# Reordered start-up for the first two image pairs, double-buffered group moments, and finer waits between the operand copies and the convolution

A Trainium2 kernel in raw Bass, reviewed for correctness before it was run.

## The reference

~~~python
import numpy as np
import jax
import jax.numpy as jnp
def _softmax(x, axis=-1):
    return jax.nn.softmax(x, axis=axis)
def _gelu(x):
    return jax.nn.gelu(x, approximate=True)
def _silu(x):
    return jax.nn.silu(x)
def _sigmoid(x):
    return jax.nn.sigmoid(x)
def _layernorm(x, axis=-1, eps=1e-05):
    m = jnp.mean(x, axis=axis, keepdims=True)
    v = jnp.var(x, axis=axis, keepdims=True)
    return (x - m) / jnp.sqrt(v + eps)
def _scatter_add(tgt, idx, src, axis=0):
    return tgt.at[idx].add(src)
def _segment_sum(src, seg, n):
    return jax.ops.segment_sum(src, seg, n)
kernel_name = 'mk_conv_preact_d1_conv_nchw256_r4_735293'
def setup_inputs(seed: int=0):
    np.random.seed(seed)
    _w = jnp.asarray
    def _rec_inputs():
        import jax
        import jax.numpy as jnp
        _gk = jax.random.key(seed)
        x = -0.0002091 + 1 * jax.random.normal(jax.random.fold_in(_gk, 1), (32, 64, 56, 56), jnp.float32)
        return x
    x = _rec_inputs()
    def _L0_conv_setup():
        import jax, jax.numpy as jnp
        import numpy as np
        B, CIN, COUT, H, W, K, KH, KW = (32, 64, 64, 56, 56, 4, 3, 3)
        STRIDE, PAD = ((1, 1), [(1, 1), (1, 1)])
        key = jax.random.key(seed)
        ks = jax.random.split(key, 8)
        s_w = 1.0 / np.sqrt(CIN * KH * KW)
        return {'x': jax.random.normal(ks[0], (B, CIN, H, W), jnp.float32), 'weight': jax.random.normal(ks[1], (K, COUT, CIN, KH, KW), jnp.float32) * s_w, 'bias': jax.random.normal(ks[2], (K, COUT), jnp.float32) * s_w, 'fc1_w': jax.random.normal(ks[3], (K, CIN), jnp.float32) / np.sqrt(CIN), 'fc1_b': jax.random.normal(ks[4], (K,), jnp.float32) * 0.01, 'fc2_w': jax.random.normal(ks[5], (K, K), jnp.float32) / np.sqrt(K), 'fc2_b': jax.random.normal(ks[6], (K,), jnp.float32) * 0.01}
    _L0_conv_all = _L0_conv_setup()
    _L0_conv_in = {k: v for k, v in _L0_conv_all.items() if k in ('weight', 'bias', 'fc1_w', 'fc1_b', 'fc2_w', 'fc2_b')}
    del _L0_conv_all
    return {'x': x, 'L0_conv_weight': _L0_conv_in['weight'], 'L0_conv_bias': _L0_conv_in['bias'], 'L0_conv_fc1_w': _L0_conv_in['fc1_w'], 'L0_conv_fc1_b': _L0_conv_in['fc1_b'], 'L0_conv_fc2_w': _L0_conv_in['fc2_w'], 'L0_conv_fc2_b': _L0_conv_in['fc2_b']}
def reference(x, L0_conv_weight, L0_conv_bias, L0_conv_fc1_w, L0_conv_fc1_b, L0_conv_fc2_w, L0_conv_fc2_b):
    import jax
    import jax.numpy as jnp
    def _L0_conv_ref(x, weight, bias, fc1_w, fc1_b, fc2_w, fc2_b):
        import jax, jax.numpy as jnp
        import numpy as np
        B, CIN, COUT, H, W, K, KH, KW = (32, 64, 64, 56, 56, 4, 3, 3)
        STRIDE, PAD = ((1, 1), [(1, 1), (1, 1)])
        pooled = x.mean(axis=(2, 3))
        a = jax.nn.relu(jnp.einsum('bc,kc->bk', pooled, fc1_w) + fc1_b)
        att = jax.nn.softmax(jnp.einsum('bk,jk->bj', a, fc2_w) + fc2_b, axis=1)
        agg_w = jnp.einsum('bk,koihw->boihw', att, weight)
        agg_b = att @ bias
        def conv_one(xi, wi):
            return jax.lax.conv_general_dilated(xi[None], wi, window_strides=STRIDE, padding=PAD, dimension_numbers=('NCHW', 'OIHW', 'NCHW'))[0]
        out = jax.vmap(conv_one)(x, agg_w)
        return out + agg_b[:, :, None, None]
    def _gn(v, G=32, eps=1e-05):
        B_, C_, H_, W_ = v.shape
        g = v.reshape(B_, G, C_ // G, H_, W_)
        m = jnp.mean(g, axis=(2, 3, 4), keepdims=True)
        s = jnp.var(g, axis=(2, 3, 4), keepdims=True)
        return ((g - m) / jnp.sqrt(s + eps)).reshape(v.shape)
    def _ln_c(v, eps=1e-06):
        m = jnp.mean(v, axis=1, keepdims=True)
        s = jnp.var(v, axis=1, keepdims=True)
        return (v - m) / jnp.sqrt(s + eps)
    def _ln_t(v, eps=1e-05):
        m = jnp.mean(v, axis=-1, keepdims=True)
        s = jnp.var(v, axis=-1, keepdims=True)
        return (v - m) / jnp.sqrt(s + eps)
    def _to_tokens(v):
        B_, C_, H_, W_ = v.shape
        return v.reshape(B_, C_, H_ * W_).transpose(0, 2, 1)
    def _from_tokens(t, like):
        B_, C_, H_, W_ = like.shape
        return t.transpose(0, 2, 1).reshape(B_, C_, H_, W_)
    x = x + _L0_conv_ref(_gn(x), L0_conv_weight, L0_conv_bias, L0_conv_fc1_w, L0_conv_fc1_b, L0_conv_fc2_w, L0_conv_fc2_b)
    return x
_drawn_inputs = setup_inputs
def setup_inputs(seed=0):
    import zlib
    import numpy as np
    out = dict(_drawn_inputs(seed))
    spreads = {}
    factors = {'L0_conv_bias': 3.014,
     'L0_conv_fc1_w': 8.0,
     'L0_conv_fc1_b': 8.0,
     'L0_conv_fc2_w': 8.0,
     'L0_conv_fc2_b': 8.0}
    for name, (base, spread) in spreads.items():
        noise = np.random.default_rng([zlib.crc32(name.encode()), seed]).standard_normal(out[name].shape)
        drawn = base * np.exp(spread * noise) if base else spread * noise
        out[name] = jnp.asarray(drawn.astype(out[name].dtype))
    for name, factor in factors.items():
        out[name] = (out[name] * factor).astype(out[name].dtype)
    return out
~~~

## The kernel before

This version passed the check below.

~~~python
import concourse.bass as bass
from concourse import mybir
from concourse.alu_op_type import AluOpType as ALU
from contextlib import ExitStack
B, C, H, W, K, TAPS = 32, 64, 56, 56, 4, 9
PAIRS = B // 2
P = 2 * C
PIX = H * W
PW = W + 2
PAD = (H + 2) * PW
ROWS = 8
GROUPS = H // ROWS
GN = ROWS * W
TOP = 4 * GN
TAP_ORDER = (0, 1, 2, 6, 8, 3, 4, 5, 7)
CENTRE = TAP_ORDER.index(4)
LO_TAPS = 5
XSCALE = 512.0
WLIMIT = 32000.0
EPS = 1e-5
FC1, BIAS, B1, FC2, B2 = 0, K, 2 * K, 3 * K, 3 * K + K * K
SMALL = B2 + K
W_SEM = 16 * 8
H_SEM = 16 * 4
L_SEM = 16 * 2
O_SEM = 16 * 2
def dynamic_conv(nc, x, w_t, small, out):
    fp32, fp16 = mybir.dt.float32, mybir.dt.float16
    ACT, AX = mybir.ActivationFunctionType, mybir.AxisListType
    x_d = x.rearrange("(p i) c h w -> p (i c) (h w)", i=2)
    out_d = out.rearrange("(p i) c h w -> p (i c) (h w)", i=2)
    ctx = ExitStack()
    with ctx:
        def sb(name, shape, dt=fp32):
            return ctx.enter_context(nc.sbuf_tensor(name, shape, dt))
        def sem(name):
            return ctx.enter_context(nc.semaphore(name))
        x_sb = [sb(f"x{i}", [P, PIX]) for i in range(2)]
        o_sb = [sb(f"o{i}", [P, PIX]) for i in range(2)]
        xh = sb("xh", [P, PAD], fp16)
        xl = sb("xl", [P, PAD], fp16)
        LOW, BELOW, RIGHT = range(3)
        mov = [[sb(f"mov{i}{m}", [P, 3, PAD], fp16) for m in range(2)] for i in range(2)]
        w_sb = sb("w_sb", [P, K, TAPS * C])
        mix = sb("mix", [P, TAPS * C])
        wh = sb("wh", [P, TAPS * C], fp16)
        wl = sb("wl", [P, TAPS * C], fp16)
        st_hi = [[sb(f"st_hi{i}{m}", [P, TAPS * C], fp16) for m in range(2)] for i in range(2)]
        st_lo = [[sb(f"st_lo{i}{m}", [P, LO_TAPS * C], fp16) for m in range(2)] for i in range(2)]
        small_sb = sb("small_sb", [P, SMALL])
        group = sb("group", [P, P])
        image = sb("image", [P, P])
        ones = sb("ones", [P, P])
        eye = sb("eye", [P, C])
        CONSTS = (EPS, -0.5, 1.5, XSCALE, -XSCALE)
        consts = sb("consts", [P, len(CONSTS)])
        warm = sb("warm", [P, 1])
        wpart = sb("wpart", [P, 1])
        wmax = sb("wmax", [P, 1])
        stats = sb("stats", [P, GROUPS, 6])
        mv = sb("mv", [P, 2])
        gm = sb("gm", [P, 2])
        dev = sb("dev", [P, 1])
        dev2 = sb("dev2", [P, 1])
        gvar = sb("gvar", [P, 1])
        pooled = sb("pooled", [P, 1])
        noff = sb("noff", [P, 1])
        var = sb("var", [P, 1])
        root = sb("root", [P, 1])
        newton = sb("newton", [P, 4])
        rstd = sb("rstd", [P, 1])
        sums = sb("sums", [P, K + 1])
        hid = sb("hid", [P, K])
        prod = sb("prod", [P, K, K])
        logit = sb("logit", [P, K])
        logit_b = sb("logit_b", [P, K])
        nmax = sb("nmax", [P, 1])
        ex = sb("ex", [P, K])
        exsum = sb("exsum", [P, 1])
        rsum = sb("rsum", [P, 1])
        bprod = sb("bprod", [P, K])
        bsum = sb("bsum", [P, 1])
        wrange = sb("wrange", [P, 1])
        wrecip = sb("wrecip", [P, 1])
        att = [sb(f"att{i}", [P, K]) for i in range(2)]
        std = [sb(f"std{i}", [P, 1]) for i in range(2)]
        xsc = [sb(f"xsc{i}", [P, 1]) for i in range(2)]
        xof = [sb(f"xof{i}", [P, 1]) for i in range(2)]
        wsc = [sb(f"wsc{i}", [P, 1]) for i in range(2)]
        par = [sb(f"par{i}", [P, 2]) for i in range(2)]
        out_par = [sb(f"out_par{i}", [P, 2]) for i in range(2)]
        acc = [ctx.enter_context(nc.psum_tensor(f"acc{t}", [P, 512], fp32)) for t in range(GROUPS)]
        tiny = ctx.enter_context(nc.psum_tensor("tiny", [P, 512], fp32))
        s_const = sem("s_const")
        s_sel = sem("s_sel")
        s_warm = sem("s_warm")
        s_zero = sem("s_zero")
        s_wpart = sem("s_wpart")
        s_wmax = sem("s_wmax")
        x_top = [sem(f"x_top{i}") for i in range(2)]
        x_bot = [sem(f"x_bot{i}") for i in range(2)]
        dch = sem("dch")
        s_mv = sem("s_mv")
        s_gm = sem("s_gm")
        s_gcopy = sem("s_gcopy")
        pch = sem("pch")
        s_norm = sem("s_norm")
        s_sums = sem("s_sums")
        s_fc1 = sem("s_fc1")
        s_logit = sem("s_logit")
        s_exp = sem("s_exp")
        s_par = sem("s_par")
        s_part = sem("s_part")
        s_mix = sem("s_mix")
        s_wh = sem("s_wh")
        s_wl = sem("s_wl")
        s_xn = sem("s_xn")
        s_xh = sem("s_xh")
        s_xl = sem("s_xl")
        s_same = sem("s_same")
        w_in = [sem(f"w_in{i}") for i in range(2)]
        h_in = [sem(f"h_in{i}") for i in range(2)]
        l_in = [sem(f"l_in{i}") for i in range(2)]
        s_conv = sem("s_conv")
        s_outp = sem("s_outp")
        s_res = sem("s_res")
        stored = [sem(f"stored{i}") for i in range(2)]
        def const(value):
            n = CONSTS.index(value)
            return consts[:, n:n + 1]
        def plane(t):
            return t.rearrange("p (r c) -> p r c", c=PW)
        def inner(t, half):
            r0 = half * H // 2
            return plane(t)[:, 1 + r0:1 + r0 + H // 2, 1:1 + W]
        def rows_of(t, half):
            return t.rearrange("p (r c) -> p r c", c=W)[:, half * H // 2:(half + 1) * H // 2, :]
        halves = (slice(0, C), slice(C, P))
        block = ctx.enter_context(nc.Block())
        @block.sync
        def _(sp):
            def load(p, i):
                sp.dma_start(x_sb[i][:, 0:TOP], x_d[p, :, 0:TOP]).then_inc(x_top[i], 16)
                sp.dma_start(x_sb[i][:, TOP:PIX], x_d[p, :, TOP:PIX]).then_inc(x_bot[i], 16)
            def spread_weights(p, i):
                sp.wait_ge(s_wh, p + 1)
                for m in range(2):
                    for half in halves:
                        sp.dma_start(st_hi[i][m][half, :], wh[halves[m], :]).then_inc(w_in[i], 16)
                sp.wait_ge(s_wl, p + 1)
                for m in range(2):
                    own, other = halves[m], halves[1 - m]
                    sp.dma_start(st_lo[i][m][own, :], wl[own, 0:LO_TAPS * C]).then_inc(w_in[i], 16)
                    sp.dma_start(st_lo[i][m][other, 0:(LO_TAPS - 1) * C],
                                 wl[own, LO_TAPS * C:TAPS * C]).then_inc(w_in[i], 16)
            def spread_high(p, i, free):
                sp.wait_ge(s_xh, 2 * (p + 1))
                if free:
                    sp.wait_ge(s_conv, GROUPS * (p - 1))
                for kind, shift in ((BELOW, PW), (RIGHT, 1)):
                    for m in range(2):
                        own, other = halves[m], halves[1 - m]
                        sp.dma_start(mov[i][m][other, kind, 0:PAD - shift],
                                     xh[own, shift:PAD]).then_inc(h_in[i], 16)
            def spread_low(p, i):
                sp.wait_ge(s_xl, 2 * (p + 1))
                for m in range(2):
                    own, other = halves[m], halves[1 - m]
                    sp.dma_start(mov[i][m][other, LOW, :], xl[own, :]).then_inc(l_in[i], 16)
            def store_top(p, i):
                sp.wait_ge(s_res, GROUPS * p + TOP // GN)
                sp.dma_start(out_d[p, :, 0:TOP], o_sb[i][:, 0:TOP]).then_inc(stored[i], 16)
            def store_bottom(p, i):
                sp.wait_ge(s_res, GROUPS * (p + 1))
                sp.dma_start(out_d[p, :, TOP:PIX], o_sb[i][:, TOP:PIX]).then_inc(stored[i], 16)
            def step(p, i, more, free=True):
                spread_high(p, i, free)
                spread_low(p, i)
                if more:
                    load(p + 2, i)
                spread_weights(p, i)
                store_top(p - 1, 1 - i)
                store_bottom(p - 1, 1 - i)
            sp.dma_start(x_sb[0][:, 0:TOP], x_d[0, :, 0:TOP]).then_inc(x_top[0], 16)
            sp.dma_start(x_sb[0][:, TOP:PIX], x_d[0, :, TOP:PIX]).then_inc(x_bot[0], 16)
            sp.dma_start(small_sb[:], small).then_inc(s_const, 16)
            for half in halves:
                sp.dma_start(w_sb[half, :, :], w_t).then_inc(s_const, 16)
            load(1, 1)
            spread_high(0, 0, free=False)
            spread_low(0, 0)
            spread_weights(0, 0)
            load(2, 0)
            step(1, 1, True, free=False)
            with sp.Fori(1, PAIRS // 2 - 1) as q:
                step(2 * q, 0, True)
                step(2 * q + 1, 1, True)
            step(PAIRS - 2, 0, False)
            step(PAIRS - 1, 1, False)
            store_top(PAIRS - 1, 1)
            for t in range(TOP // GN, GROUPS):
                sp.wait_ge(s_res, GROUPS * (PAIRS - 1) + t + 1)
                bank = slice(t * GN, (t + 1) * GN)
                sp.dma_start(out_d[PAIRS - 1, :, bank], o_sb[1][:, bank]).then_inc(stored[1], 16)
            sp.wait_ge(stored[0], O_SEM * PAIRS // 2)
            sp.wait_ge(stored[1], O_SEM * PAIRS // 2 + 16 * (GROUPS - 1 - TOP // GN))
        @block.gpsimd
        def _(pool):
            nc.gpsimd.memset(group[:], 0.5)
            nc.gpsimd.memset(image[:], 1.0)
            nc.gpsimd.memset(ones[:], 1.0)
            nc.gpsimd.memset(eye[:], 0.0)
            for n, value in enumerate(CONSTS):
                last = nc.gpsimd.memset(consts[:, n:n + 1], value)
            last.then_inc(s_sel, 1)
            pool.wait_ge(s_sel, 1)
            pairs_of = group[:].rearrange("k (g j) -> k g j", j=2)
            nc.gpsimd.affine_select(out=pairs_of, in_=pairs_of, compare_op=ALU.is_ge, fill=0.0, base=0,
                                    pattern=[[-2, P // 2], [0, 2]], channel_multiplier=1).then_inc(s_sel, 1)
            pool.wait_ge(s_sel, 2)
            nc.gpsimd.affine_select(out=pairs_of, in_=pairs_of, compare_op=ALU.is_ge, fill=0.0, base=1,
                                    pattern=[[2, P // 2], [0, 2]], channel_multiplier=-1).then_inc(s_sel, 1)
            low = image[:, 0:C]
            nc.gpsimd.affine_select(out=low, in_=low, compare_op=ALU.is_ge, fill=0.0, base=C - 1,
                                    pattern=[[0, C]], channel_multiplier=-1)
            high = image[:, C:P]
            nc.gpsimd.affine_select(out=high, in_=high, compare_op=ALU.is_ge, fill=0.0, base=-C,
                                    pattern=[[0, C]], channel_multiplier=1)
            nc.gpsimd.affine_select(out=eye[:], in_=eye[:], compare_op=ALU.not_equal, fill=1.0, base=0,
                                    pattern=[[-1, C]], channel_multiplier=1).then_inc(s_sel, 1)
            pool.wait_ge(s_sel, 4)
            nc.gpsimd.affine_select(out=eye[:], in_=eye[:], compare_op=ALU.not_equal, fill=1.0, base=-C,
                                    pattern=[[-1, C]], channel_multiplier=1).then_inc(s_sel, 1)
            pool.wait_ge(s_wpart, 1)
            nc.gpsimd.partition_all_reduce(wmax[:], wpart[:], P, bass.bass_isa.ReduceOp.max).then_inc(s_wmax, 1)
            CHAIN = 12
            def link(n, ins):
                ins.then_inc(pch, 1)
                pool.wait_ge(pch, n)
            def group_stats(p, i):
                n = CHAIN * p
                tt = nc.gpsimd.tensor_tensor
                pool.wait_ge(s_gcopy, p + 1)
                link(n + 1, tt(dev[:], mv[:, 0:1], gm[:, 0:1], ALU.subtract))
                link(n + 2, tt(dev2[:], dev[:], dev[:], ALU.mult))
                link(n + 3, tt(gvar[:], dev2[:], gm[:, 1:2], ALU.add))
                link(n + 4, tt(var[:], gvar[:], const(EPS), ALU.add))
                link(n + 5, tt(root[:], var[:], const(-0.5), ALU.pow))
                link(n + 6, tt(newton[:, 0:1], root[:], root[:], ALU.mult))
                link(n + 7, tt(newton[:, 1:2], newton[:, 0:1], var[:], ALU.mult))
                link(n + 8, tt(newton[:, 2:3], newton[:, 1:2], const(-0.5), ALU.mult))
                link(n + 9, tt(newton[:, 3:4], newton[:, 2:3], const(1.5), ALU.add))
                link(n + 10, tt(rstd[:], root[:], newton[:, 3:4], ALU.mult))
                tt(std[i][:], var[:], rstd[:], ALU.mult)
                tt(sums[:, K:K + 1], var[:], rstd[:], ALU.mult)
                tt(xsc[i][:], rstd[:], const(XSCALE), ALU.mult)
                link(n + 11, tt(pooled[:], dev[:], rstd[:], ALU.mult))
                tt(sums[:, 0:K], small_sb[:, FC1:FC1 + K], pooled[:].to_broadcast([P, K]),
                   ALU.mult).then_inc(s_sums, 1)
                link(n + 12, tt(noff[:], gm[:, 0:1], const(-XSCALE), ALU.mult))
                tt(xof[i][:], noff[:], rstd[:], ALU.mult).then_inc(s_norm, 1)
            pool.wait_ge(s_const, 16 * 3)
            with pool.Fori(0, PAIRS // 2) as q:
                group_stats(2 * q, 0)
                group_stats(2 * q + 1, 1)
        @block.vector
        def _(dve):
            LINKS = 11
            def link(n, ins):
                ins.then_inc(dch, 1)
                dve.wait_ge(dch, n)
            def channel_stats(p, i, nth):
                n = LINKS * p
                for t in range(GROUPS):
                    if t == 0:
                        dve.wait_ge(x_top[i], 16 * nth)
                    if t == TOP // GN:
                        dve.wait_ge(x_bot[i], 16 * nth)
                    last = nc.vector.bn_stats(stats[:, t, :], x_sb[i][:, t * GN:(t + 1) * GN])
                link(n + 1, last)
            def channel_moments():
                nc.vector.bn_aggr(mv[:], stats[:]).then_inc(s_mv, 1)
            def logits(p, i):
                n = LINKS * p
                dve.wait_ge(s_fc1, p + 1)
                nc.vector.tensor_scalar(wrange[:], tiny[:, 2 + K:3 + K], wmax[:], None, ALU.add)
                link(n + 2, nc.vector.tensor_tensor(hid[:], tiny[:, 2:2 + K], small_sb[:, B1:B1 + K], ALU.add))
                fc2 = small_sb[:, FC2:FC2 + K * K].rearrange("p (j k) -> p j k", k=K)
                link(n + 3, nc.vector.scalar_tensor_tensor(
                    out=prod[:], in0=hid[:].unsqueeze(1).to_broadcast([P, K, K]), scalar=0.0, in1=fc2,
                    op0=ALU.max, op1=ALU.mult))
                link(n + 4, nc.vector.tensor_reduce(logit[:], prod[:], AX.X, ALU.add))
                link(n + 5, nc.vector.tensor_tensor(logit_b[:], logit[:], small_sb[:, B2:B2 + K], ALU.add))
                nc.vector.tensor_reduce(nmax[:], logit_b[:], AX.X, ALU.max, negate=True).then_inc(s_logit, 1)
                link(n + 6, nc.vector.reciprocal(wrecip[:], wrange[:]))
                nc.vector.tensor_scalar(wsc[i][:], wrecip[:], WLIMIT, None, ALU.mult)
                nc.vector.tensor_scalar(par[i][:, 0:1], wrange[:], 1.0 / (WLIMIT * XSCALE), None, ALU.mult)
            def softmax(p, i):
                n = LINKS * p
                dve.wait_ge(s_exp, p + 1)
                link(n + 7, nc.vector.tensor_reduce(exsum[:], ex[:], AX.X, ALU.add))
                link(n + 8, nc.vector.reciprocal(rsum[:], exsum[:]))
                link(n + 9, nc.vector.tensor_scalar(att[i][:], ex[:], rsum[:], None, ALU.mult))
                link(n + 10, nc.vector.tensor_tensor(bprod[:], att[i][:], small_sb[:, BIAS:BIAS + K], ALU.mult))
                link(n + 11, nc.vector.tensor_reduce(bsum[:], bprod[:], AX.X, ALU.add))
                nc.vector.tensor_tensor(par[i][:, 1:2], bsum[:], gm[:, 0:1], ALU.add).then_inc(s_par, 1)
            def mixture(p, i):
                for k in range(K):
                    share = dict(out=mix[:], in0=w_sb[:, k, :])
                    if k == 0:
                        last = nc.vector.tensor_scalar(**share, scalar1=att[i][:, 0:1], scalar2=None, op0=ALU.mult)
                    else:
                        last = nc.vector.scalar_tensor_tensor(**share, scalar=att[i][:, k:k + 1], in1=mix[:],
                                                              op0=ALU.mult, op1=ALU.add)
                    last.then_inc(s_part, 1)
                    dve.wait_ge(s_part, K * p + k + 1)
                centre = mix[:, CENTRE * C:(CENTRE + 1) * C]
                nc.vector.scalar_tensor_tensor(out=centre, in0=eye[:], scalar=std[i][:], in1=centre,
                                               op0=ALU.mult, op1=ALU.add).then_inc(s_mix, 1)
            def low_weights(p, i, before):
                dve.wait_ge(s_wh, p + 1)
                if before is not None:
                    dve.wait_ge(w_in[1 - i], W_SEM * before)
                nc.vector.scalar_tensor_tensor(out=wl[:], in0=mix[:], scalar=wsc[i][:], in1=wh[:],
                                               op0=ALU.mult, op1=ALU.subtract).then_inc(s_wl, 1)
            def low_inputs(p, i, before):
                if before is not None:
                    dve.wait_ge(l_in[1 - i], L_SEM * before)
                for half in range(2):
                    dve.wait_ge(s_xh, 2 * p + half + 1)
                    nc.vector.tensor_tensor(inner(xl, half), rows_of(x_sb[i], half),
                                            inner(xh, half), ALU.subtract).then_inc(s_xl, 1)
            def keep_params(p, i, free):
                dve.wait_ge(s_par, p + 1)
                if free:
                    dve.wait_ge(s_res, GROUPS * (p - 1))
                nc.vector.tensor_copy(out_par[i][:], par[i][:]).then_inc(s_outp, 1)
            def copy_high(p, i, m, free):
                if free:
                    dve.wait_ge(s_conv, GROUPS * (p - 1))
                own = halves[m]
                for kind in (LOW, BELOW, RIGHT):
                    last = nc.vector.tensor_copy(mov[i][m][own, kind, :].bitcast(fp32), xh[own, :].bitcast(fp32))
                last.then_inc(s_same, 1)
            def step(p, i, nth, before, free=True, more=True):
                if more:
                    channel_stats(p + 1, 1 - i, nth)
                keep_params(p, i, free)
                if more:
                    channel_moments()
                mixture(p, i)
                low_inputs(p, i, before)
                copy_high(p, i, 0, free)
                low_weights(p, i, before)
                if more:
                    logits(p + 1, 1 - i)
                copy_high(p, i, 1, free)
                if more:
                    softmax(p + 1, 1 - i)
            nc.vector.memset(warm[:], 0.0).then_inc(s_warm, 1)
            nc.vector.memset(xh[:].bitcast(fp32), 0.0)
            nc.vector.memset(xl[:].bitcast(fp32), 0.0)
            for i in range(2):
                for m in range(2):
                    last = nc.vector.memset(st_lo[i][m][halves[1 - m], (LO_TAPS - 1) * C:LO_TAPS * C], 0.0)
            last.then_inc(s_zero, 1)
            channel_stats(0, 0, 1)
            channel_moments()
            dve.wait_ge(s_const, 16 * 3)
            nc.vector.tensor_reduce(wpart[:], w_sb[:], AX.XY, ALU.max,
                                    apply_absolute_value=True).then_inc(s_wpart, 1)
            dve.wait_ge(s_wmax, 1)
            logits(0, 0)
            softmax(0, 0)
            keep_params(0, 0, False)
            mixture(0, 0)
            low_inputs(0, 0, None)
            copy_high(0, 0, 0, False)
            copy_high(0, 0, 1, False)
            low_weights(0, 0, None)
            channel_stats(1, 1, 1)
            channel_moments()
            logits(1, 1)
            softmax(1, 1)
            step(1, 1, 2, 1, free=False)
            with dve.Fori(1, PAIRS // 2 - 1) as q:
                step(2 * q, 0, q + 1, q)
                step(2 * q + 1, 1, q + 2, q + 1)
            step(PAIRS - 2, 0, PAIRS // 2, PAIRS // 2 - 1)
            step(PAIRS - 1, 1, None, PAIRS // 2, more=False)
        @block.scalar
        def _(act):
            def normalise(p, i):
                act.wait_ge(s_norm, p + 1)
                for half in range(2):
                    v = rows_of(x_sb[i], half)
                    nc.scalar.activation(v, v, ACT.Identity, bias=xof[i][:], scale=xsc[i][:]).then_inc(s_xn, 1)
            def high_weights(p, i, before):
                act.wait_ge(s_mix, p + 1)
                if before is not None:
                    act.wait_ge(w_in[1 - i], W_SEM * before)
                nc.scalar.activation(wh[:], mix[:], ACT.Copy, scale=wsc[i][:]).then_inc(s_wh, 1)
            def high_inputs(p, i, before):
                if before is not None:
                    act.wait_ge(s_same, 2 * p)
                    act.wait_ge(h_in[1 - i], H_SEM * before)
                for half in range(2):
                    act.wait_ge(s_xn, 2 * p + half + 1)
                    nc.scalar.activation(inner(xh, half), rows_of(x_sb[i], half), ACT.Copy).then_inc(s_xh, 1)
            def group_copy(p):
                act.wait_ge(s_gm, p + 1)
                nc.scalar.activation(gm[:], tiny[:, 0:2], ACT.Copy).then_inc(s_gcopy, 1)
            def exponentials(p):
                act.wait_ge(s_logit, p + 1)
                nc.scalar.activation(ex[:], logit_b[:], ACT.Exp, bias=nmax[:]).then_inc(s_exp, 1)
            def results(p, i, t, before):
                if t == 0:
                    act.wait_ge(s_outp, p + 1)
                    if before is not None:
                        act.wait_ge(stored[i], O_SEM * before)
                act.wait_ge(s_conv, GROUPS * p + t + 1)
                nc.scalar.activation(o_sb[i][:, t * GN:(t + 1) * GN], acc[t][:, 0:GN], ACT.Identity,
                                     bias=out_par[i][:, 1:2], scale=out_par[i][:, 0:1]).then_inc(s_res, 1)
            def step(p, i, before, res_before=None, more=True):
                def out(*banks):
                    for t in banks:
                        results(p - 1, 1 - i, t, res_before)
                out(0)
                if more:
                    group_copy(p + 1)
                high_weights(p, i, before)
                out(1, 2)
                if more:
                    normalise(p + 1, 1 - i)
                out(3)
                if more:
                    exponentials(p + 1)
                out(4, 5)
                if more:
                    high_inputs(p + 1, 1 - i, before + 1 if i == 0 else before)
                out(6)
            act.wait_ge(s_warm, 1)
            nc.scalar.activation(warm[:], warm[:], ACT.Exp)
            act.wait_ge(s_zero, 1)
            group_copy(0)
            normalise(0, 0)
            exponentials(0)
            high_inputs(0, 0, None)
            high_weights(0, 0, None)
            group_copy(1)
            normalise(1, 1)
            exponentials(1)
            high_inputs(1, 1, 1)
            step(1, 1, 1)
            step(2, 0, 1)
            with act.Fori(1, PAIRS // 2 - 1) as q:
                step(2 * q + 1, 1, q + 1, q)
                step(2 * q + 2, 0, q + 1, q)
            step(PAIRS - 1, 1, PAIRS // 2, PAIRS // 2 - 1, more=False)
            for t in range(GROUPS):
                results(PAIRS - 1, 1, t, PAIRS // 2 - 1)
        @block.tensor
        def _(pe):
            def group_means(p):
                pe.wait_ge(s_mv, p + 1)
                nc.tensor.matmul(tiny[:, 0:2], group[:], mv[:], start=True, stop=True).then_inc(s_gm, 1)
            def image_sums(p):
                pe.wait_ge(s_sums, p + 1)
                nc.tensor.matmul(tiny[:, 2:3 + K], image[:], sums[:], start=True, stop=True).then_inc(s_fc1, 1)
            def convolve(p, i, t, free):
                if free:
                    pe.wait_ge(s_res, GROUPS * (p - 1) + t + 1)
                blocks = [(st_hi, n, LOW, tap // 3, tap % 3) for n, tap in enumerate(TAP_ORDER)]
                blocks += [(st_lo, n, BELOW, 0, n) for n in range(3)]
                blocks += [(st_lo, 3, RIGHT, 2, 0), (st_lo, 4, LOW, 2, 2)]
                for n, (st, slot, kind, kh, kw) in enumerate(blocks):
                    for m in range(2):
                        r0 = t * ROWS + kh
                        last = nc.tensor.matmul(acc[t][halves[m], 0:GN], st[i][m][:, slot * C:(slot + 1) * C],
                                                plane(mov[i][m][:, kind, :])[:, r0:r0 + ROWS, kw:kw + W],
                                                start=n == 0, stop=n == len(blocks) - 1)
                last.then_inc(s_conv, 1)
            def step(p, i, nth, free=True, visits=((1, group_means, 2), (3, image_sums, 2))):
                pe.wait_ge(w_in[i], W_SEM * nth)
                pe.wait_ge(h_in[i], H_SEM * nth)
                pe.wait_ge(l_in[i], L_SEM * nth)
                pe.wait_ge(s_same, 2 * (p + 1))
                for t in range(GROUPS):
                    convolve(p, i, t, free)
                    for bank, sums_of, ahead in visits:
                        if t == bank:
                            sums_of(p + ahead)
            pe.wait_ge(s_sel, 5)
            group_means(0)
            image_sums(0)
            step(0, 0, 1, free=False, visits=((0, group_means, 1), (2, image_sums, 1),
                                              (5, group_means, 2), (6, image_sums, 2)))
            step(1, 1, 1)
            with pe.Fori(1, PAIRS // 2 - 1) as q:
                step(2 * q, 0, q + 1)
                step(2 * q + 1, 1, q + 1)
            step(PAIRS - 2, 0, PAIRS // 2, visits=())
            step(PAIRS - 1, 1, PAIRS // 2, visits=())
def kernel(x, L0_conv_weight, L0_conv_bias, L0_conv_fc1_w, L0_conv_fc1_b, L0_conv_fc2_w, L0_conv_fc2_b):
    import numpy as np
    import concourse.bacc as bacc
    from concourse.bass_utils import run_bass_kernel_spmd
    w = np.asarray(L0_conv_weight).reshape(K, C, C, TAPS)[..., list(TAP_ORDER)]
    arrays = {
        "x": np.ascontiguousarray(x),
        "w_t": np.ascontiguousarray(w.transpose(2, 0, 3, 1).reshape(C, K, TAPS * C)),
        "small": np.ascontiguousarray(np.concatenate([
            np.tile(np.asarray(L0_conv_fc1_w).T, (2, 1)),
            np.tile(np.asarray(L0_conv_bias).T, (2, 1)),
            np.tile(np.asarray(L0_conv_fc1_b)[None], (P, 1)),
            np.tile(np.asarray(L0_conv_fc2_w).reshape(1, K * K), (P, 1)),
            np.tile(np.asarray(L0_conv_fc2_b)[None], (P, 1)),
        ], axis=1)),
    }
    nc = bacc.Bacc("TRN2", target_bir_lowering=False, num_devices=1)
    ins = [nc.dram_tensor(n, a.shape, mybir.dt.from_np(a.dtype), kind="ExternalInput").ap()
           for n, a in arrays.items()]
    out = nc.dram_tensor("out", (B, C, H, W), mybir.dt.float32, kind="ExternalOutput").ap()
    dynamic_conv(nc, *ins, out)
    r = run_bass_kernel_spmd(nc, [arrays], core_ids=[0])
    return r.results[0]["out"]
~~~

## The change

The change shortens the start-up and the per-pair wait of the convolution. The statistics of pair 1 move forward into the time when the Vector engine waits for the weight maximum, and `gm` gets two buffers so that the moments of two pairs can be live together. `copy_high` now works by operand kind and signals `s_same` three times per pair. The Tensor engine runs the low-weight blocks first and waits for each kind just before it uses it, so matmuls can start before the `LOW` plane is complete.

~~~diff
--- before.py
+++ after.py
@@ -58,9 +58,8 @@
         wpart = sb("wpart", [P, 1])
         wmax = sb("wmax", [P, 1])
         stats = sb("stats", [P, GROUPS, 6])
         mv = sb("mv", [P, 2])
-        gm = sb("gm", [P, 2])
         dev = sb("dev", [P, 1])
         dev2 = sb("dev2", [P, 1])
         gvar = sb("gvar", [P, 1])
         pooled = sb("pooled", [P, 1])
@@ -81,8 +80,9 @@
         bprod = sb("bprod", [P, K])
         bsum = sb("bsum", [P, 1])
         wrange = sb("wrange", [P, 1])
         wrecip = sb("wrecip", [P, 1])
+        gm = [sb(f"gm{i}", [P, 2]) for i in range(2)]
         att = [sb(f"att{i}", [P, K]) for i in range(2)]
         std = [sb(f"std{i}", [P, 1]) for i in range(2)]
         xsc = [sb(f"xsc{i}", [P, 1]) for i in range(2)]
         xof = [sb(f"xof{i}", [P, 1]) for i in range(2)]
@@ -187,10 +187,10 @@
             for half in halves:
                 sp.dma_start(w_sb[half, :, :], w_t).then_inc(s_const, 16)
             load(1, 1)
             spread_high(0, 0, free=False)
+            spread_weights(0, 0)
             spread_low(0, 0)
-            spread_weights(0, 0)
             load(2, 0)
             step(1, 1, True, free=False)
             with sp.Fori(1, PAIRS // 2 - 1) as q:
                 step(2 * q, 0, True)
@@ -240,11 +240,11 @@
             def group_stats(p, i):
                 n = CHAIN * p
                 tt = nc.gpsimd.tensor_tensor
                 pool.wait_ge(s_gcopy, p + 1)
-                link(n + 1, tt(dev[:], mv[:, 0:1], gm[:, 0:1], ALU.subtract))
+                link(n + 1, tt(dev[:], mv[:, 0:1], gm[i][:, 0:1], ALU.subtract))
                 link(n + 2, tt(dev2[:], dev[:], dev[:], ALU.mult))
-                link(n + 3, tt(gvar[:], dev2[:], gm[:, 1:2], ALU.add))
+                link(n + 3, tt(gvar[:], dev2[:], gm[i][:, 1:2], ALU.add))
                 link(n + 4, tt(var[:], gvar[:], const(EPS), ALU.add))
                 link(n + 5, tt(root[:], var[:], const(-0.5), ALU.pow))
                 link(n + 6, tt(newton[:, 0:1], root[:], root[:], ALU.mult))
                 link(n + 7, tt(newton[:, 1:2], newton[:, 0:1], var[:], ALU.mult))
@@ -256,9 +256,9 @@
                 tt(xsc[i][:], rstd[:], const(XSCALE), ALU.mult)
                 link(n + 11, tt(pooled[:], dev[:], rstd[:], ALU.mult))
                 tt(sums[:, 0:K], small_sb[:, FC1:FC1 + K], pooled[:].to_broadcast([P, K]),
                    ALU.mult).then_inc(s_sums, 1)
-                link(n + 12, tt(noff[:], gm[:, 0:1], const(-XSCALE), ALU.mult))
+                link(n + 12, tt(noff[:], gm[i][:, 0:1], const(-XSCALE), ALU.mult))
                 tt(xof[i][:], noff[:], rstd[:], ALU.mult).then_inc(s_norm, 1)
             pool.wait_ge(s_const, 16 * 3)
             with pool.Fori(0, PAIRS // 2) as q:
                 group_stats(2 * q, 0)
@@ -302,9 +302,9 @@
                 link(n + 8, nc.vector.reciprocal(rsum[:], exsum[:]))
                 link(n + 9, nc.vector.tensor_scalar(att[i][:], ex[:], rsum[:], None, ALU.mult))
                 link(n + 10, nc.vector.tensor_tensor(bprod[:], att[i][:], small_sb[:, BIAS:BIAS + K], ALU.mult))
                 link(n + 11, nc.vector.tensor_reduce(bsum[:], bprod[:], AX.X, ALU.add))
-                nc.vector.tensor_tensor(par[i][:, 1:2], bsum[:], gm[:, 0:1], ALU.add).then_inc(s_par, 1)
+                nc.vector.tensor_tensor(par[i][:, 1:2], bsum[:], gm[i][:, 0:1], ALU.add).then_inc(s_par, 1)
             def mixture(p, i):
                 for k in range(K):
                     share = dict(out=mix[:], in0=w_sb[:, k, :])
                     if k == 0:
@@ -334,13 +334,13 @@
                 dve.wait_ge(s_par, p + 1)
                 if free:
                     dve.wait_ge(s_res, GROUPS * (p - 1))
                 nc.vector.tensor_copy(out_par[i][:], par[i][:]).then_inc(s_outp, 1)
-            def copy_high(p, i, m, free):
+            def copy_high(p, i, kind, free):
                 if free:
                     dve.wait_ge(s_conv, GROUPS * (p - 1))
-                own = halves[m]
-                for kind in (LOW, BELOW, RIGHT):
+                for m in range(2):
+                    own = halves[m]
                     last = nc.vector.tensor_copy(mov[i][m][own, kind, :].bitcast(fp32), xh[own, :].bitcast(fp32))
                 last.then_inc(s_same, 1)
             def step(p, i, nth, before, free=True, more=True):
                 if more:
@@ -349,13 +349,14 @@
                 if more:
                     channel_moments()
                 mixture(p, i)
                 low_inputs(p, i, before)
-                copy_high(p, i, 0, free)
+                copy_high(p, i, BELOW, free)
                 low_weights(p, i, before)
                 if more:
                     logits(p + 1, 1 - i)
-                copy_high(p, i, 1, free)
+                copy_high(p, i, RIGHT, free)
+                copy_high(p, i, LOW, free)
                 if more:
                     softmax(p + 1, 1 - i)
             nc.vector.memset(warm[:], 0.0).then_inc(s_warm, 1)
             nc.vector.memset(xh[:].bitcast(fp32), 0.0)
@@ -368,19 +369,20 @@
             channel_moments()
             dve.wait_ge(s_const, 16 * 3)
             nc.vector.tensor_reduce(wpart[:], w_sb[:], AX.XY, ALU.max,
                                     apply_absolute_value=True).then_inc(s_wpart, 1)
+            channel_stats(1, 1, 1)
             dve.wait_ge(s_wmax, 1)
             logits(0, 0)
             softmax(0, 0)
+            dve.wait_ge(s_norm, 1)
+            channel_moments()
             keep_params(0, 0, False)
             mixture(0, 0)
             low_inputs(0, 0, None)
-            copy_high(0, 0, 0, False)
-            copy_high(0, 0, 1, False)
             low_weights(0, 0, None)
-            channel_stats(1, 1, 1)
-            channel_moments()
+            for kind in (BELOW, RIGHT, LOW):
+                copy_high(0, 0, kind, False)
             logits(1, 1)
             softmax(1, 1)
             step(1, 1, 2, 1, free=False)
             with dve.Fori(1, PAIRS // 2 - 1) as q:
@@ -401,16 +403,16 @@
                     act.wait_ge(w_in[1 - i], W_SEM * before)
                 nc.scalar.activation(wh[:], mix[:], ACT.Copy, scale=wsc[i][:]).then_inc(s_wh, 1)
             def high_inputs(p, i, before):
                 if before is not None:
-                    act.wait_ge(s_same, 2 * p)
+                    act.wait_ge(s_same, 3 * p)
                     act.wait_ge(h_in[1 - i], H_SEM * before)
                 for half in range(2):
                     act.wait_ge(s_xn, 2 * p + half + 1)
                     nc.scalar.activation(inner(xh, half), rows_of(x_sb[i], half), ACT.Copy).then_inc(s_xh, 1)
-            def group_copy(p):
+            def group_copy(p, i):
                 act.wait_ge(s_gm, p + 1)
-                nc.scalar.activation(gm[:], tiny[:, 0:2], ACT.Copy).then_inc(s_gcopy, 1)
+                nc.scalar.activation(gm[i][:], tiny[:, 0:2], ACT.Copy).then_inc(s_gcopy, 1)
             def exponentials(p):
                 act.wait_ge(s_logit, p + 1)
                 nc.scalar.activation(ex[:], logit_b[:], ACT.Exp, bias=nmax[:]).then_inc(s_exp, 1)
             def results(p, i, t, before):
@@ -426,9 +428,9 @@
                     for t in banks:
                         results(p - 1, 1 - i, t, res_before)
                 out(0)
                 if more:
-                    group_copy(p + 1)
+                    group_copy(p + 1, 1 - i)
                 high_weights(p, i, before)
                 out(1, 2)
                 if more:
                     normalise(p + 1, 1 - i)
@@ -441,14 +443,14 @@
                 out(6)
             act.wait_ge(s_warm, 1)
             nc.scalar.activation(warm[:], warm[:], ACT.Exp)
             act.wait_ge(s_zero, 1)
-            group_copy(0)
+            group_copy(0, 0)
             normalise(0, 0)
             exponentials(0)
+            group_copy(1, 1)
             high_inputs(0, 0, None)
             high_weights(0, 0, None)
-            group_copy(1)
             normalise(1, 1)
             exponentials(1)
             high_inputs(1, 1, 1)
             step(1, 1, 1)
@@ -466,15 +468,19 @@
                 nc.tensor.matmul(tiny[:, 0:2], group[:], mv[:], start=True, stop=True).then_inc(s_gm, 1)
             def image_sums(p):
                 pe.wait_ge(s_sums, p + 1)
                 nc.tensor.matmul(tiny[:, 2:3 + K], image[:], sums[:], start=True, stop=True).then_inc(s_fc1, 1)
-            def convolve(p, i, t, free):
+            def convolve(p, i, t, nth, free):
                 if free:
                     pe.wait_ge(s_res, GROUPS * (p - 1) + t + 1)
-                blocks = [(st_hi, n, LOW, tap // 3, tap % 3) for n, tap in enumerate(TAP_ORDER)]
-                blocks += [(st_lo, n, BELOW, 0, n) for n in range(3)]
+                blocks = [(st_lo, n, BELOW, 0, n) for n in range(3)]
                 blocks += [(st_lo, 3, RIGHT, 2, 0), (st_lo, 4, LOW, 2, 2)]
+                blocks += [(st_hi, n, LOW, tap // 3, tap % 3) for n, tap in enumerate(TAP_ORDER)]
                 for n, (st, slot, kind, kh, kw) in enumerate(blocks):
+                    if t == 0 and kind != blocks[n - 1][2]:
+                        pe.wait_ge(s_same, 3 * p + (BELOW, RIGHT, LOW).index(kind) + 1)
+                        if kind == LOW:
+                            pe.wait_ge(l_in[i], L_SEM * nth)
                     for m in range(2):
                         r0 = t * ROWS + kh
                         last = nc.tensor.matmul(acc[t][halves[m], 0:GN], st[i][m][:, slot * C:(slot + 1) * C],
                                                 plane(mov[i][m][:, kind, :])[:, r0:r0 + ROWS, kw:kw + W],
@@ -482,20 +488,20 @@
                 last.then_inc(s_conv, 1)
             def step(p, i, nth, free=True, visits=((1, group_means, 2), (3, image_sums, 2))):
                 pe.wait_ge(w_in[i], W_SEM * nth)
                 pe.wait_ge(h_in[i], H_SEM * nth)
-                pe.wait_ge(l_in[i], L_SEM * nth)
-                pe.wait_ge(s_same, 2 * (p + 1))
                 for t in range(GROUPS):
-                    convolve(p, i, t, free)
+                    convolve(p, i, t, nth, free)
                     for bank, sums_of, ahead in visits:
                         if t == bank:
                             sums_of(p + ahead)
             pe.wait_ge(s_sel, 5)
             group_means(0)
             image_sums(0)
-            step(0, 0, 1, free=False, visits=((0, group_means, 1), (2, image_sums, 1),
-                                              (5, group_means, 2), (6, image_sums, 2)))
+            pe.wait_ge(s_logit, 1)
+            group_means(1)
+            image_sums(1)
+            step(0, 0, 1, free=False, visits=((3, group_means, 2), (5, image_sums, 2)))
             step(1, 1, 1)
             with pe.Fori(1, PAIRS // 2 - 1) as q:
                 step(2 * q, 0, q + 1)
                 step(2 * q + 1, 1, q + 1)
~~~

## The check

The check is the build for the chip, then a run in the instruction-level simulator with its race detector on. The run must end, and the outputs must be finite and agree with the reference within bounds. The ways it can end:

A. it passes
B. a data race: two accesses to the same memory (SBUF, PSUM or DRAM) that nothing orders, a PSUM bank conflict among them
C. a semaphore race: a wait that different increments can meet, or an increment or clear that is not ordered with a wait and can change what the wait sees
D. deadlock or hang: instructions wait on each other for ever, whether the build finds the cycle, the simulator stops, or the run times out
E. NaN or inf turns up in an output or on the way
F. wrong values: finite, but they differ from the reference by more than the check allows
G. a read of memory that was never written or still holds another tile's data, or an access out of bounds
H. the build refuses the kernel: no space, an operand or instruction that the hardware rules do not allow, or a check of the builder such as low-precision accumulation
I. the chip stops the program with an error

## The review, before the run

**Least trusted place: the `dch` numbering in the Vector prologue.**
- `link(n, ins)` does `ins.then_inc(dch, 1)` and then `dve.wait_ge(dch, n)`. The targets are absolute: `n = LINKS * p` with `LINKS = 11`. `channel_stats` takes link 1, `logits` takes 2 to 6, and `softmax` takes 7 to 11.
- The numbering holds only if all eleven links of pair p are issued before `channel_stats(p + 1, ...)`. The old prologue did that, because `channel_stats(1, 1, 1)` came after `softmax(0, 0)`. With `dch` at 11, its increment gave 12.
- The new order is `channel_stats(0, 0, 1)`, `channel_moments()`, the `wpart` reduce, `channel_stats(1, 1, 1)`, and only then `logits(0, 0)`.
- `channel_stats(0, 0, 1)` brings `dch` to 1. Neither `bn_aggr` (which increments `s_mv`) nor the reduce (`s_wpart`) touches it.
- `channel_stats(1, 1, 1)` has n = 11. Its last `bn_stats` brings `dch` to 2, and `link(n + 1, last)` waits for 12.
- Only Vector instructions increment `dch`. The missing ten come from `logits(0, 0)` and `softmax(0, 0)`, which stand behind this wait in the same stream, so it can never be met.
- No hunk alters `LINKS`, `link` or `channel_stats`.

**What the other engines do then.**
- PE completes `group_means(0)` and `image_sums(0)`, then stays at `pe.wait_ge(s_logit, 1)`.
- ACT completes `group_copy(0, 0)` and `normalise(0, 0)`, then stays in `exponentials(0)` on `s_logit`.
- Pool finishes `group_stats` for pair 0 and waits for `s_gcopy` 2.
- SP issues its loads and waits for `s_xh` 2.
- Nothing outside the Vector stream can release it.

**Could something fail before that?**
- `stats`: the second `bn_stats` series overwrites what `bn_aggr` read. Both are on the in-order Vector queue, with the `wpart` reduce between them. This is a write after a read, so it is a small race risk.
- `x_sb[1]`: `load(1, 1)` is issued before any blocking SP wait, so `x_top[1]` and `x_bot[1]` reach 16.
- `tiny`: `image_sums(0)` writes the bank after ACT read it, ordered by `s_gcopy`, Pool and `s_sums`.
- Build: `gm` only gains a second [P, 2] buffer. The new wait values are linear in the loop variable, like the old ones.

**The rest, if `dch` were renumbered.**
- `mv`: `dve.wait_ge(s_norm, 1)` precedes the second `bn_aggr`. Pool's reads for pair 0 are then finished, and PE's read is finished through `s_gm`.
- `tiny` for pair 1: PE waits for `s_logit` 1, which follows both Vector reads of `tiny`.
- `gm[i]`: pair p uses index p mod 2 in `group_copy`, `group_stats` and `softmax`. It is rewritten two pairs later, after both readers.
- `s_same`: three increments per pair, always in the order BELOW, RIGHT, LOW. PE waits for 3p+1, 3p+2 and 3p+3, and ACT waits for 3p before it rewrites `xh`. These agree.
- `blocks[n - 1][2]` at n = 0 is LOW, so the BELOW wait is emitted. `l_in` is awaited before the first LOW block at t = 0, and that block is `(st_lo, 4, LOW, 2, 2)`.
- `start=n == 0` and `stop` follow the new block order, so accumulation is intact.
- SP's `spread_weights(0, 0)` before `spread_low(0, 0)` only delays `l_in`, since both sources arrive without it.
- Numerics: the same products are summed in another order.

Renumbering would be needed for ordering too. With an extra early increment, `link(2)` could pass on a stale count.

Chances: A 2%, B 3%, C 1%, D 92%, E 0%, F 1%, G 0%, H 1%, I 0%.

Forecast: D

## The result

The version failed with a data race.

~~~text
RaceCondition: Single-core race (core 0)
WRITE(stats) without proper synchronization with prior op READ(stats) which is DVE instruction #15, but this WRITE is only synchronized with DVE instructions through #14.
Prior Instruction I-443 : DVE BNStatsAggregate wait:S[dch]>=1 out=[dt.float32@mv_set:[[2, 128], [1, 2]]] in=[dt.float32@stats_set:[[42, 128], [1, 42]]]  update:S[s_mv]++1
Current Instruction I-447 : DVE BNStats wait:S[x_top1]>=16 out=[dt.float32@stats_set:[[42, 128], [1, 6]]] in=[dt.float32@x1_set:[[3136, 128], [1, 448]]] 
~~~

## The repair

A later version passed the same check. Against the failing version:

~~~diff
--- before.py
+++ after.py
@@ -100,6 +100,7 @@
         x_top = [sem(f"x_top{i}") for i in range(2)]
         x_bot = [sem(f"x_bot{i}") for i in range(2)]
         dch = sem("dch")
+        s_stats = sem("s_stats")
         s_mv = sem("s_mv")
         s_gm = sem("s_gm")
         s_gcopy = sem("s_gcopy")
@@ -265,44 +266,44 @@
                 group_stats(2 * q + 1, 1)
         @block.vector
         def _(dve):
-            LINKS = 11
+            LINKS = 10
             def link(n, ins):
                 ins.then_inc(dch, 1)
                 dve.wait_ge(dch, n)
             def channel_stats(p, i, nth):
-                n = LINKS * p
                 for t in range(GROUPS):
                     if t == 0:
                         dve.wait_ge(x_top[i], 16 * nth)
                     if t == TOP // GN:
                         dve.wait_ge(x_bot[i], 16 * nth)
                     last = nc.vector.bn_stats(stats[:, t, :], x_sb[i][:, t * GN:(t + 1) * GN])
-                link(n + 1, last)
+                last.then_inc(s_stats, 1)
+                dve.wait_ge(s_stats, p + 1)
             def channel_moments():
                 nc.vector.bn_aggr(mv[:], stats[:]).then_inc(s_mv, 1)
             def logits(p, i):
                 n = LINKS * p
                 dve.wait_ge(s_fc1, p + 1)
                 nc.vector.tensor_scalar(wrange[:], tiny[:, 2 + K:3 + K], wmax[:], None, ALU.add)
-                link(n + 2, nc.vector.tensor_tensor(hid[:], tiny[:, 2:2 + K], small_sb[:, B1:B1 + K], ALU.add))
+                link(n + 1, nc.vector.tensor_tensor(hid[:], tiny[:, 2:2 + K], small_sb[:, B1:B1 + K], ALU.add))
                 fc2 = small_sb[:, FC2:FC2 + K * K].rearrange("p (j k) -> p j k", k=K)
-                link(n + 3, nc.vector.scalar_tensor_tensor(
+                link(n + 2, nc.vector.scalar_tensor_tensor(
                     out=prod[:], in0=hid[:].unsqueeze(1).to_broadcast([P, K, K]), scalar=0.0, in1=fc2,
                     op0=ALU.max, op1=ALU.mult))
-                link(n + 4, nc.vector.tensor_reduce(logit[:], prod[:], AX.X, ALU.add))
-                link(n + 5, nc.vector.tensor_tensor(logit_b[:], logit[:], small_sb[:, B2:B2 + K], ALU.add))
+                link(n + 3, nc.vector.tensor_reduce(logit[:], prod[:], AX.X, ALU.add))
+                link(n + 4, nc.vector.tensor_tensor(logit_b[:], logit[:], small_sb[:, B2:B2 + K], ALU.add))
                 nc.vector.tensor_reduce(nmax[:], logit_b[:], AX.X, ALU.max, negate=True).then_inc(s_logit, 1)
-                link(n + 6, nc.vector.reciprocal(wrecip[:], wrange[:]))
+                link(n + 5, nc.vector.reciprocal(wrecip[:], wrange[:]))
                 nc.vector.tensor_scalar(wsc[i][:], wrecip[:], WLIMIT, None, ALU.mult)
                 nc.vector.tensor_scalar(par[i][:, 0:1], wrange[:], 1.0 / (WLIMIT * XSCALE), None, ALU.mult)
             def softmax(p, i):
                 n = LINKS * p
                 dve.wait_ge(s_exp, p + 1)
-                link(n + 7, nc.vector.tensor_reduce(exsum[:], ex[:], AX.X, ALU.add))
-                link(n + 8, nc.vector.reciprocal(rsum[:], exsum[:]))
-                link(n + 9, nc.vector.tensor_scalar(att[i][:], ex[:], rsum[:], None, ALU.mult))
-                link(n + 10, nc.vector.tensor_tensor(bprod[:], att[i][:], small_sb[:, BIAS:BIAS + K], ALU.mult))
-                link(n + 11, nc.vector.tensor_reduce(bsum[:], bprod[:], AX.X, ALU.add))
+                link(n + 6, nc.vector.tensor_reduce(exsum[:], ex[:], AX.X, ALU.add))
+                link(n + 7, nc.vector.reciprocal(rsum[:], exsum[:]))
+                link(n + 8, nc.vector.tensor_scalar(att[i][:], ex[:], rsum[:], None, ALU.mult))
+                link(n + 9, nc.vector.tensor_tensor(bprod[:], att[i][:], small_sb[:, BIAS:BIAS + K], ALU.mult))
+                link(n + 10, nc.vector.tensor_reduce(bsum[:], bprod[:], AX.X, ALU.add))
                 nc.vector.tensor_tensor(par[i][:, 1:2], bsum[:], gm[i][:, 0:1], ALU.add).then_inc(s_par, 1)
             def mixture(p, i):
                 for k in range(K):
@@ -370,6 +371,7 @@
             dve.wait_ge(s_const, 16 * 3)
             nc.vector.tensor_reduce(wpart[:], w_sb[:], AX.XY, ALU.max,
                                     apply_absolute_value=True).then_inc(s_wpart, 1)
+            dve.wait_ge(s_mv, 1)
             channel_stats(1, 1, 1)
             dve.wait_ge(s_wmax, 1)
             logits(0, 0)
~~~

## Which parts matter

Each of these was run through the same check:

- the repair without its part at lines 273 to 273 (from `n = LINKS * p`) of the failing version: passed the check
- only the part of the repair at lines 301 to 373 (from `link(n + 7, nc.vector.tensor_reduce(exsum[:], ex[:], AX.X, ALU.add))`) of the failing version: deadlocked ("DeadlockException: Deadlock detected! / simulate(): machine quiescent with 14 timeline(s) still parked — deadlock: /   core 0 I-1220: parked on SemWait { wait: SyncWait { sync_type: semaphore, id: 118, ant_name: Some("s_logit"), wait_mode: sem_ge_imm, wait_value: Some(1), wait_reg: None }, receive_overhead_ns: 12 }")
- the repair without its part at lines 268 to 268 (from `LINKS = 11`) of the failing version: deadlocked ("DeadlockException: Deadlock detected! / simulate(): machine quiescent with 54 timeline(s) still parked — deadlock: /   core 0 I-1343: parked on DeviceAcquire { device: Engine { engine: PE, component: WAIT_STAGE }, role: OTHER, parts: DeviceParts { mask: 65535, mode: 0 } }")
- the repair without its part at lines 287 to 295 (from `link(n + 2, nc.vector.tensor_tensor(hid[:], tiny[:, 2:2 + K], small_sb`) of the failing version: deadlocked ("DeadlockException: Deadlock detected! / simulate(): machine quiescent with 26 timeline(s) still parked — deadlock: /   core 0 I-1216: parked on SemWait { wait: SyncWait { sync_type: semaphore, id: 119, ant_name: Some("s_logit"), wait_mode: sem_ge_imm, wait_value: Some(1), wait_reg: None }, receive_overhead_ns: 12 }")
- only the part of the repair at lines 103 to 103 (from `s_mv = sem("s_mv")`) of the failing version: failed with a data race, as before
- only the part of the repair at lines 268 to 268 (from `LINKS = 11`) of the failing version: failed with a data race, as before

## Why

**The fault that was reported.** The change moved `channel_stats(1, 1, 1)` in the Vector prologue from after `softmax(0, 0)` to just behind the `wpart` reduce. Its `bn_stats` instructions write `stats`, which `nc.vector.bn_aggr(mv[:], stats[:]).then_inc(s_mv, 1)` of pair 0 reads. No wait on the Vector engine between the two covers that read.

The numbers in the message can be counted out from the code:
- The prologue has seven memsets: `warm`, `xh`, `xl` and four on `st_lo`. These are Vector instructions 1 to 7.
- The seven `bn_stats` of pair 0 are 8 to 14, and the `bn_aggr` is 15.
- `link(n + 1, last)` with p = 0 waits for `dch` 1, which instruction 14 signals.
- After that the Vector stream waits on `s_const`, which DMAs signal, and on `x_top[1]`. Neither says that instruction 15 has finished.

So the first `bn_stats` of pair 1 is "only synchronized with DVE instructions through #14". The `wpart` reduce stands between them, but its `s_wpart` increment is not awaited by the Vector engine before this write.

**Why the old order was safe.** `logits(0, 0)` begins with `dve.wait_ge(s_fc1, p + 1)`. That count depends on `s_mv` through PE, ACT, Pool and PE again, so the `bn_aggr` was known to be complete before `channel_stats(1, 1, 1)`. The move took the write to the other side of that wait. Inside `step`, `logits` still stands between each `channel_moments` and the next `channel_stats`.

**The second fault behind it.** `channel_stats(1, 1, 1)` ends by waiting for `dch` 12 (`LINKS * 1 + 1`), when `dch` has received 2 increments. The waiter is earlier in the Vector stream. The ten missing increments are in `logits(0, 0)` and `softmax(0, 0)`, later in the same stream. PE and ACT then stay on `s_logit`. The race came first because the detector stops at the first `bn_stats`, before that wait.

**What the repair does.**
- `dve.wait_ge(s_mv, 1)` before `channel_stats(1, 1, 1)` removes the race. At that point only pair 0's `bn_aggr` has incremented `s_mv`, so the wait proves that its read is done. This is a real ordering.
- With only the part at 301 to 373, which holds that wait and the `softmax` renumbering, the race is gone and the run deadlocks with `s_logit` parked. The `softmax` lines stand later in the stream, so the wait is what removed the race. The same run confirms the hidden deadlock.
- `s_stats` gives the statistics their own count, which reaches `p + 1` as long as the pairs' statistics are issued in order of p, wherever they stand among the other links. `LINKS = 10` and the shifted link numbers follow from taking that link out of `dch`.
- These pieces need one another. Without 287 to 295, the first link in `logits` waits for 2 with `dch` at 1, and the run deadlocks. Without 268, pair 1 waits for 12 with `dch` at 11, and the run deadlocks.
- Removing `n = LINKS * p` from `channel_stats` is only tidying: the repair without it passed.
- Declaring `s_stats` alone, or `LINKS = 10` alone, leaves the race.

The `gm` buffers, the three-step `s_same` and the new block order are untouched by the repair, and the version passes with them.

Not run: the repair without the `s_mv` wait, and the `s_mv` wait alone in the failing version.

## On a chip

The reported overwrite is unlikely to do harm, since a whole reduce stands between the two on the in-order queue. The Trainium skill's "VectorE: DVE Perf Modes" says that the next Vector operation does not start until the pipe has emptied, but also that an operation which is not held starts earlier, and it measures stale reads after writes and not this write-after-read case, so it is not settled. The hidden wait for `dch` 12 would hang a chip, since by the code only later instructions of the same stream can supply the increments; this rests on the code and on the simulator's deadlock in the partial run.

## The review in hindsight

The review chose D, and the deadlock it worked out is real: the run with only the part at 301 to 373 hung on `s_logit`. It was not the first failure.

The review also had the right pair of accesses in hand: "`stats`: the second `bn_stats` series overwrites what `bn_aggr` read." The step that went wrong follows: "Both are on the in-order Vector queue, with the `wpart` reduce between them. This is a write after a read, so it is a small race risk." It took queue order as nearly enough, left 3% for B, and named no wait that covers the read.

The code would have settled it. The last Vector-signalled wait before the new write is `dch` 1, on the `bn_stats` just before the `bn_aggr`, and the old prologue had `dve.wait_ge(s_fc1, p + 1)` in between.

Order in the stream would then have picked the letter: the first unordered `bn_stats` is issued before the `link` whose wait cannot be met.

## What to carry to other kernels

When an instruction is moved earlier past a wait, list every buffer it writes and find the wait that now covers each earlier reader, readers on the same engine included; queue order did not satisfy this check. A semaphore with absolute per-iteration targets also fixes the issue order, so work pulled ahead of its iteration needs its own count or new targets. When one move causes two faults, place both in the stream: here the race was issued before the impossible wait, and it decided how the run failed.
